# Prologue weight loading and projection pacing, softmax key sums of the last two query blocks moved to TensorE, and reordering of the attention tail and final layer norm

A Trainium2 kernel in raw Bass for eight cores, reviewed for correctness before it was run.

## The reference

~~~python
import numpy as np
import jax
import jax.numpy as jnp
def _softmax(x, axis=-1):
    return jax.nn.softmax(x, axis=axis)
def _gelu(x):
    return jax.nn.gelu(x, approximate=True)
def _silu(x):
    return jax.nn.silu(x)
def _sigmoid(x):
    return jax.nn.sigmoid(x)
def _layernorm(x, axis=-1, eps=1e-5):
    m = jnp.mean(x, axis=axis, keepdims=True)
    v = jnp.var(x, axis=axis, keepdims=True)
    return (x - m) / jnp.sqrt(v + eps)
def _scatter_add(tgt, idx, src, axis=0):
    return tgt.at[idx].add(src)
def _segment_sum(src, seg, n):
    return jax.ops.segment_sum(src, seg, n)
kernel_name = 'mk_seq_postln_d1_jaxref_2048_823dc1'
def setup_inputs(seed: int = 0):
    np.random.seed(seed)
    _w = jnp.asarray
    def _L0_attn_setup():
        import jax, jax.numpy as jnp
        import numpy as np
        import math
        B, T, DIM, NH = (2, 2048, 2048, 16)
        HD = DIM // NH
        def rotate_half(x):
            h = x.shape[-1] // 2
            return jnp.concatenate([-x[..., h:], x[..., :h]], axis=-1)
        def rope_tables(t_len, rot_dim, base=10000.0, dtype=jnp.float32):
            inv_freq = 1.0 / base ** (jnp.arange(0, rot_dim, 2, dtype=dtype) / rot_dim)
            t = jnp.arange(t_len, dtype=dtype)
            ang = jnp.einsum('i,j->ij', t, inv_freq)
            return (jnp.sin(ang), jnp.cos(ang))
        def apply_rope(q, k, sin, cos):
            h = q.shape[-1] // 2
            q1, q2 = (q[..., :h], q[..., h:])
            k1, k2 = (k[..., :h], k[..., h:])
            sin = sin[None, None]
            cos = cos[None, None]
            q1r = q1 * cos + rotate_half(q1) * sin
            k1r = k1 * cos + rotate_half(k1) * sin
            return (jnp.concatenate([q1r, q2], axis=-1), jnp.concatenate([k1r, k2], axis=-1))
        key = jax.random.key(seed)
        ks = jax.random.split(key, 5)
        s = 1.0 / math.sqrt(DIM)
        return {'x': jax.random.normal(ks[0], (B, T, DIM), jnp.float32), 'wq': jax.random.normal(ks[1], (DIM, DIM), jnp.float32) * s, 'wk': jax.random.normal(ks[2], (DIM, DIM), jnp.float32) * s, 'wv': jax.random.normal(ks[3], (DIM, DIM), jnp.float32) * s, 'wo': jax.random.normal(ks[4], (DIM, DIM), jnp.float32) * s}
    _L0_attn_in = _L0_attn_setup()
    def _L0_ffn_setup():
        import jax, jax.numpy as jnp
        import numpy as np
        DIM = 2048
        HID = 5632
        ZERO_POINT = 128.0
        def _qlinear(x, wq, scale):
            W = (wq.astype(jnp.float32) - ZERO_POINT) * scale[:, None]
            return jnp.einsum('bsd,hd->bsh', x, W)
        key = jax.random.key(seed)
        ks = jax.random.split(key, 7)
        B, S = (4, 2048)
        sg = jax.random.uniform(ks[1], (HID,)) * (0.02 / np.sqrt(DIM)) + 0.0001
        su = jax.random.uniform(ks[3], (HID,)) * (0.02 / np.sqrt(DIM)) + 0.0001
        sd = jax.random.uniform(ks[5], (DIM,)) * (0.02 / np.sqrt(HID)) + 0.0001
        return {'x': jax.random.normal(ks[0], (B, S, DIM), dtype=jnp.float32), 'wq_gate': jax.random.randint(ks[2], (HID, DIM), 0, 256, dtype=jnp.int32), 's_gate': sg, 'wq_up': jax.random.randint(ks[4], (HID, DIM), 0, 256, dtype=jnp.int32), 's_up': su, 'wq_down': jax.random.randint(ks[6], (DIM, HID), 0, 256, dtype=jnp.int32), 's_down': sd}
    _L0_ffn_in = _L0_ffn_setup()
    _d = {
        "L0_attn_x": _L0_attn_in["x"],
        "L0_attn_wq": _L0_attn_in["wq"],
        "L0_attn_wk": _L0_attn_in["wk"],
        "L0_attn_wv": _L0_attn_in["wv"],
        "L0_attn_wo": _L0_attn_in["wo"],
        "L0_ffn_wq_gate": _L0_ffn_in["wq_gate"],
        "L0_ffn_s_gate": _L0_ffn_in["s_gate"],
        "L0_ffn_wq_up": _L0_ffn_in["wq_up"],
        "L0_ffn_s_up": _L0_ffn_in["s_up"],
        "L0_ffn_wq_down": _L0_ffn_in["wq_down"],
        "L0_ffn_s_down": _L0_ffn_in["s_down"],
    }
    _x0 = _d["L0_attn_x"]
    _d["L0_attn_x"] = jax.random.normal(jax.random.fold_in(jax.random.key(seed), 1), (8, 2048, 2048), dtype=_x0.dtype)
    del _x0
    return _d
def reference(L0_attn_x, L0_attn_wq, L0_attn_wk, L0_attn_wv, L0_attn_wo, L0_ffn_wq_gate, L0_ffn_s_gate, L0_ffn_wq_up, L0_ffn_s_up, L0_ffn_wq_down, L0_ffn_s_down):
    def _L0_attn_ref(x, wq, wk, wv, wo):
        import jax, jax.numpy as jnp
        import numpy as np
        import math
        B, T, DIM, NH = (2, 2048, 2048, 16)
        HD = DIM // NH
        def rotate_half(x):
            h = x.shape[-1] // 2
            return jnp.concatenate([-x[..., h:], x[..., :h]], axis=-1)
        def rope_tables(t_len, rot_dim, base=10000.0, dtype=jnp.float32):
            inv_freq = 1.0 / base ** (jnp.arange(0, rot_dim, 2, dtype=dtype) / rot_dim)
            t = jnp.arange(t_len, dtype=dtype)
            ang = jnp.einsum('i,j->ij', t, inv_freq)
            return (jnp.sin(ang), jnp.cos(ang))
        def apply_rope(q, k, sin, cos):
            h = q.shape[-1] // 2
            q1, q2 = (q[..., :h], q[..., h:])
            k1, k2 = (k[..., :h], k[..., h:])
            sin = sin[None, None]
            cos = cos[None, None]
            q1r = q1 * cos + rotate_half(q1) * sin
            k1r = k1 * cos + rotate_half(k1) * sin
            return (jnp.concatenate([q1r, q2], axis=-1), jnp.concatenate([k1r, k2], axis=-1))
        b, t, c = x.shape
        def proj(w):
            return (x @ w.T).reshape(b, t, NH, HD).transpose(0, 2, 1, 3)
        q, k, v = (proj(wq), proj(wk), proj(wv))
        sin, cos = rope_tables(t, HD, dtype=x.dtype)
        q, k = apply_rope(q, k, sin, cos)
        att = jnp.einsum('bhqd,bhkd->bhqk', q, k) * (1.0 / math.sqrt(HD))
        att = jax.nn.softmax(att, axis=-1)
        y = jnp.einsum('bhqk,bhkd->bhqd', att, v)
        y = y.transpose(0, 2, 1, 3).reshape(b, t, c)
        return y @ wo.T
    def _L0_ffn_ref(x, wq_gate, s_gate, wq_up, s_up, wq_down, s_down):
        import jax, jax.numpy as jnp
        import numpy as np
        DIM = 2048
        HID = 5632
        ZERO_POINT = 128.0
        def _qlinear(x, wq, scale):
            W = (wq.astype(jnp.float32) - ZERO_POINT) * scale[:, None]
            return jnp.einsum('bsd,hd->bsh', x, W)
        gate = _qlinear(x, wq_gate, s_gate)
        gate = jax.nn.silu(gate)
        up = _qlinear(x, wq_up, s_up)
        return _qlinear(gate * up, wq_down, s_down)
    x = L0_attn_x
    x = _layernorm(x + _L0_attn_ref(x, L0_attn_wq, L0_attn_wk, L0_attn_wv, L0_attn_wo), axis=-1)
    x = _layernorm(x + _L0_ffn_ref(x, L0_ffn_wq_gate, L0_ffn_s_gate, L0_ffn_wq_up, L0_ffn_s_up, L0_ffn_wq_down, L0_ffn_s_down), axis=-1)
    return x
~~~

## The kernel before

This version passed the check below.

Parts that the change does not touch are left out, as marked.

~~~python
import math
import numpy as np
import ml_dtypes
import concourse.bass as bass
import concourse.mybir as mybir
from concourse.bass_utils import run_bass_kernel_spmd
F32 = mybir.dt.float32
BF16 = mybir.dt.bfloat16
I32 = mybir.dt.int32
AF = mybir.ActivationFunctionType
AL = mybir.AluOpType
bfdt = ml_dtypes.bfloat16
T = 2048
D = 2048
NH = 16
HD = 128
HID = 5632
NT = 16
NDI = 16
NHT = 44
NG = 11
NM = 4 * NH
NU = 8 * NM
C_SHIFT = 24.0
ASCL = 1.0 / math.sqrt(HD)
EPS = 1e-5
ARENA_F32_COLS = 53120
KB = 1024
OFF_XT = 0
OFF_WO = 64 * KB
OFF_QT = 96 * KB
OFF_KT = 104 * KB
OFF_V = 112 * KB
OFF_VTS = 120 * KB
OFF_W = 124 * KB
OFF_P = 144 * KB
OFF_COS = 160 * KB
OFF_GTB = 164 * KB
OFF_RT1 = 168 * KB
OFF_RT2 = 170 * KB
OFF_ACC = 176 * KB
OFF_ACCB = 184 * KB
OFF_LROW = 186 * KB
OFF_RB = 190 * KB
OFF_YST = 194 * KB
OFF_YU = 197 * KB
NW = 5
NP = 8
OFF_YTB = 0
OFF_X1T = 32 * KB
OFF_ROU = 144 * KB
OFF_XRS = 160 * KB
OFF_X1O = 176 * KB
OFF_GU = (192 * KB, 0, 8 * KB)
OFF_GS = 16 * KB
OFF_XC = 24 * KB
OFF_HT = 64 * KB
OFF_WD = 152 * KB
OFF_SD = 168 * KB
OFF_RR = 176 * KB
OFF_R = (32 * KB, 40 * KB, 48 * KB, 56 * KB, 192 * KB, 0, 8 * KB, 16 * KB)
OFF_C = 204 * KB
OFF_ONB = OFF_C
OFF_SG = OFF_C + 256
OFF_SU = OFF_C + 432
OFF_LQ = OFF_C + 624
OFF_RLQ = OFF_C + 656
OFF_BST = OFF_C + 704
OFF_MV = OFF_C + 896
OFF_SDV = OFF_C + 912
OFF_RS = OFF_C + 920
OFF_NM = OFF_C + 928
# ... lines 73 to 77 left out
def build_program():
    nc = bass.Bass("TRN2", target_bir_lowering=False)
    x_h = nc.dram_tensor("x", [T, D], F32, kind="ExternalInput").ap()
    xT_h = nc.dram_tensor("xT_c", [NDI, 128, 2048], F32, kind="ExternalInput").ap()
    wq_h = nc.dram_tensor("wq_c", [NH, 128, D], F32, kind="ExternalInput").ap()
    wk_h = nc.dram_tensor("wk_c", [NH, 128, D], F32, kind="ExternalInput").ap()
    wv_h = nc.dram_tensor("wv_c", [NH, 128, D], F32, kind="ExternalInput").ap()
    wo_h = nc.dram_tensor("wo_T", [D, D], F32, kind="ExternalInput").ap()
    wg_h = nc.dram_tensor("wg_c", [NHT, 128, 2048], I32, kind="ExternalInput").ap()
    wu_h = nc.dram_tensor("wu_c", [NHT, 128, 2048], I32, kind="ExternalInput").ap()
    wd_h = nc.dram_tensor("wd_c", [4 * NG, 128, 2048], I32, kind="ExternalInput").ap()
    sg_h = nc.dram_tensor("sg_c", [128, NHT], F32, kind="ExternalInput").ap()
    su_h = nc.dram_tensor("su_c", [128, NHT], F32, kind="ExternalInput").ap()
    sd_h = nc.dram_tensor("sd_b", [128, 2048], F32, kind="ExternalInput").ap()
    out_h = nc.dram_tensor("out", [T, D], F32, kind="ExternalOutput").ap()
    y_sp = nc.dram_tensor("y_sp", [NH, 128, T], BF16, kind="Internal").ap()
    rl_sp = nc.dram_tensor("rl_sp", [NM, 512], F32, kind="Internal").ap()
    x1f = nc.dram_tensor("x1f", [T, D], F32, kind="Internal").ap()
    x1t_sp = nc.dram_tensor("x1t_sp", [8, 128, D], BF16, kind="Internal").ap()
    r_sp = nc.dram_tensor("r_sp", [T // 2, D], F32, kind="Internal").ap()
# ... lines 98 to 105 left out
    AB = nc.alloc_sbuf_tensor("AB", [128, ARENA_F32_COLS], F32)
    PS = nc.alloc_psum_tensor("PS", [128, 4096], F32)
# ... lines 108 to 110 left out
    def bf16(off_b, p, cols):
        return AB.ap()[0:p, off_b // 4: off_b // 4 + cols // 2].bitcast(BF16)
    def bank(b, n=1):
        return ps_ap[:, b * 512:(b + n) * 512]
    XT = bf16(OFF_XT, 128, NDI * 2048)
    QT = [bf16(OFF_QT + i * 4096, 128, 2048) for i in range(2)]
    KT = [bf16(OFF_KT + i * 4096, 128, 2048) for i in range(2)]
    V = [bf16(OFF_V + i * 4096, 128, 2048) for i in range(2)]
    VTS = bf16(OFF_VTS, 128, 2048)
    W = [bf16(OFF_W + i * 4096, 128, 2048) for i in range(NW)]
    P = [bf16(OFF_P + i * 2048, 128, 1024) for i in range(NP)]
    COS = bf16(OFF_COS, 64, 2048)
    GTB = bf16(OFF_GTB, 64, 2048)
    RT1 = [bf16(OFF_RT1 + i * 1024, 64, 512) for i in range(2)]
    RT2 = [bf16(OFF_RT2 + i * 1024, 64, 512) for i in range(2)]
    ACC = [f32(OFF_ACC + i * 4096, 128, 1024) for i in range(2)]
    ACCB = [bf16(OFF_ACCB + i * 1024, 128, 512) for i in range(2)]
    LROW = [f32(OFF_LROW + i * 2048, 1, 512) for i in range(2)]
    LQ = [f32(OFF_LQ + i * 16, 128, 4) for i in range(2)]
    RLQ = [f32(OFF_RLQ + i * 16, 128, 4) for i in range(2)]
    RB = [f32(OFF_RB + i * 2048, 128, 512) for i in range(2)]
    YST = [bf16(OFF_YST + i * 1024, 128, 512) for i in range(3)]
    YU = [f32(OFF_YU + i * 2048, 128, 512) for i in range(3)]
    ONB = bf16(OFF_ONB, 128, 128)
    def x_block(di, c):
        x0 = (c // 2) * NDI * 1024 + di * 1024 + (c % 2) * 512
        return XT[:, x0:x0 + 512]
    YTB = [bf16(OFF_YTB + i * 16 * KB, 128, NH * 512) for i in range(2)]
    WO = [bf16(OFF_WO + y * 4096, 128, 2048) for y in range(8)] + [W[3], W[4], W[0], W[1], QT[0], KT[0], VTS, V[0]]
# ... lines 140 to 142 left out
    TS = [V[1], W[2]]
    XRS = [f32(OFF_XRS + i * 8192, 128, 2048) for i in range(2)]
    ROU = [f32(OFF_ROU + i * 8192, 128, 2048) for i in range(2)]
    X1O = [f32(OFF_X1O + i * 8192, 128, 2048) for i in range(2)]
    BST = [f32(OFF_BST + i * 96, 128, 24) for i in range(2)]
    MV = [f32(OFF_MV + i * 8, 128, 2) for i in range(2)]
    SDV = [f32(OFF_SDV + i * 4, 128, 1) for i in range(2)]
    RS = [f32(OFF_RS + i * 4, 128, 1) for i in range(2)]
    NMR = [f32(OFF_NM + i * 4, 128, 1) for i in range(2)]
    HT = bf16(OFF_HT, 128, NHT * 1024)
    GW = [bf16(OFF_GU[i], 128, 2048) for i in range(3)]
    UW = [bf16(OFF_GU[i] + 4096, 128, 2048) for i in range(3)]
    GS = [f32(OFF_GS + i * 4096, 128, 1024) for i in range(2)]
    WD = ([bf16(OFF_WD + i * 4096, 128, 2048) for i in range(4)] + [bf16(OFF_RR + i * 4096, 128, 2048) for i in range(4)]
          + [bf16(OFF_GS + i * 4096, 128, 2048) for i in range(2)])
    SDB = f32(OFF_SD, 128, 2048)
    RR = [f32(OFF_RR + i * 2048, 128, 512) for i in range(8)]
    T2 = [f32(OFF_RR + i * 8192, 128, 2048) for i in range(2)]
    XC = [f32(OFF_XC + i * 2048, 128, 512) for i in range(4)]
    R = [f32(OFF_R[i], 128, 2048) for i in range(8)]
    SGC = f32(OFF_SG, 128, NHT)
    SUC = f32(OFF_SU, 128, NHT)
# ... lines 165 to 167 left out
    RS2 = [f32(OFF_RS2 + i * 32, 128, 8) for i in range(2)]
    NM2 = [f32(OFF_NM2 + i * 32, 128, 8) for i in range(2)]
    def sem(name):
        return nc.alloc_semaphore(name)
    c_tab = sem("c_tab")
    xt_ld = [sem(f"xt_ld{i}") for i in range(NDI)]
    wp_ld = [sem(f"wp_ld{i}") for i in range(2)]
    w_ld = [sem(f"w_ld{i}") for i in range(NW)]
    wo_ld = [sem(f"wo_ld{i}") for i in range(8)]
    pe_pro = sem("pe_pro"); pe_job = sem("pe_job"); pe_s = sem("pe_s"); pe_pv = sem("pe_pv"); pe_l = sem("pe_l")
    act_pro = sem("act_pro"); act_job = sem("act_job"); act_exp = sem("act_exp"); act_l = sem("act_l"); act_yu = sem("act_yu")
    dve_pro = sem("dve_pro"); dve_rp = sem("dve_rp"); dve_rope = sem("dve_rope")
    dve_acc = sem("dve_acc"); dve_r = sem("dve_r"); dve_y = sem("dve_y")
    vt_ld = [sem(f"vt_ld{i}") for i in range(4)]
    lq_ld = [sem(f"lq_ld{i}") for i in range(2)]
# ... lines 183 to 205 left out
    def kinds_freed(h):
        return "KVQ" if h < 2 or h >= 10 else "VKQ"
    def jobs_of(h):
        if h == 1:
            return [(h, k, c) for k in "VQ" for c in range(4)]
        if h < 10:
            return [(h, k, c) for k in "VKQ" for c in range(4)]
        return ([(h, "K", c) for c in range(4)] + [(h, "Q", 0)] + [(h, "V", c) for c in range(4)]
                + [(h, "Q", c) for c in range(1, 4)])
    W_PIECES = ((0, 8), (8, NDI))
    def w_loaded(wi):
        return 16 * (wi // NW + (1 if wi % NW == 4 else 0))
    JOBS = [j for h in range(1, NH) for j in jobs_of(h)]
    NJ = len(JOBS)
    JOB_NO = {j: n for n, j in enumerate(JOBS)}
    W_NO = {(h, k): 3 * h + n for h in range(NH) for n, k in enumerate(kinds_freed(h))}
    W_OF = {n: hk for hk, n in W_NO.items()}
    def filled(s):
        if s <= 480:
            return s * (16 * NJ - 40) // 480
        return 16 * NJ - 40 + min(40, 4 * min(s - 480, 2) + 2 * max(0, s - 482))
    def slot_of_end(n):
        return next(s for s in range(NU) if filled(s + 1) >= 16 * n + 16)
    JOB_SLOT = [slot_of_end(n) for n in range(NJ)]
    ROPE_PRO = ([(0, "K", c) for c in (0, 1)] + [(0, "Q", c) for c in (0, 1)],
                [(0, "K", c) for c in (2, 3)] + [(0, "Q", c) for c in (2, 3)])
    ROPE_AT = {s: [] for s in range(NU + 1)}
# ... lines 233 to 235 left out
        if j[1] != "V":
            ROPE_AT[JOB_SLOT[n] + 1].append(j)
    ROPES = ROPE_PRO[0] + ROPE_PRO[1] + [j for s in range(NU + 1) for j in ROPE_AT[s]]
    ROPE_NO = {j: n for n, j in enumerate(ROPES)}
    def wd_buf(gi):
        return (0, 1, 2, 3, 8, 9)[gi % 6] if gi < 4 * NG else (gi - 4 * NG) % 8
    def y_stored(m, i):
        return 16 * len([q for q in range(m + 1) if q % 3 == i and q not in (60, 61)])
    with nc.Block() as blk:
        @blk.sync
        def _(s_):
            s_.dma_start(out=COS, in_=cos_h.ap()).then_inc(c_tab, 16)
            s_.dma_start(out=GTB, in_=g_h.ap()).then_inc(c_tab, 16)
            s_.dma_start(out=ONB, in_=ones_h.ap()).then_inc(c_tab, 16)
            s_.dma_start(out=SGC, in_=sg_h).then_inc(c_tab, 16)
            s_.dma_start(out=SUC, in_=su_h).then_inc(c_tab, 16)
            def v_transpose(h, c):
                s_.dma_start_transpose(
                    V[h % 2][:, c * 512:(c + 1) * 512].rearrange("p (b t) -> p b t", b=4),
                    VTS[:, c * 512:(c + 1) * 512]).then_inc(vt_ld[c], 16)
            s_.wait_ge(act_pro, 1)
            v_transpose(0, 0)
            v_transpose(0, 1)
            s_.wait_ge(act_pro, 3)
            v_transpose(0, 2)
            v_transpose(0, 3)
            for s in range(NU + 28):
                k = s % 8
                for h in range(1, NH):
                    for c in range(4):
                        n = JOB_NO[h, "V", c]
                        if max(JOB_SLOT[n] + 1, 32 * (h - 1)) == s:
                            s_.wait_ge(act_job, n + 1)
                            if h >= 2:
                                s_.wait_ge(pe_pv, 32 * (h - 1))
                            v_transpose(h, c)
                m = (s - 14) // 8
                if k == 6 and 0 <= m < NM:
                    s_.wait_ge(act_l, m + 1)
                    if m >= 2:
                        s_.wait_ge(dve_r, m - 1)
                    s_.dma_start(out=LQ[m % 2], in_=LROW[m % 2]).then_inc(lq_ld[m % 2], 16)
                m = (s - 21) // 8
                if k == 5 and 0 <= m < NM:
# ... lines 280 to 283 left out
                if k == 7 and 0 <= m < NM:
                    s_.wait_ge(rl_st[m % 2], 16 * (m // 2 + 1))
                    if m >= 2:
                        s_.wait_ge(dve_y, m - 1)
                    s_.dma_start(out=RB[m % 2],
                                 in_=rl_sp[m:m + 1, :].to_broadcast([128, 512])).then_inc(rb_ld[m % 2], 16)
                m = (s - 30) // 8
                if k == 6 and 0 <= m < 60:
                    s_.wait_ge(dve_y, m + 1)
                    s_.dma_start(out=y_sp[m // 4][:, (m % 4) * 512:(m % 4 + 1) * 512],
                                 in_=YST[m % 3]).then_inc(y_st[m % 3], 16)
                if s == 500:
                    s_.wait_ge(pe_job, NJ)
                    for i in range(3):
                        s_.wait_ge(y_st[i], y_stored(56, i))
                    s_.dma_start(out=YTB[0][:, 0:15 * 512].rearrange("p (h t) -> p h t", h=15),
                                 in_=y_sp[0:15, :, 0:512].rearrange("h p t -> p h t")).then_inc(yt_ld[0], 16)
                if s == 504:
                    s_.wait_ge(dve_rope, len(ROPES))
                    for tt in range(2):
                        s_.dma_start(out=XRS[tt], in_=x_h[tt * 128:(tt + 1) * 128, :]).then_inc(x_ld[tt], 16)
            for i in range(3):
                s_.wait_ge(y_st[i], y_stored(57, i))
            s_.dma_start(out=YTB[1][:, 0:15 * 512].rearrange("p (h t) -> p h t", h=15),
                         in_=y_sp[0:15, :, 512:1024].rearrange("h p t -> p h t")).then_inc(yt_ld[1], 16)
            for m in (62, 63):
                s_.wait_ge(dve_y, m + 1)
                s_.dma_start(out=y_sp[m // 4][:, (m % 4) * 512:(m % 4 + 1) * 512],
                             in_=YST[m % 3]).then_inc(y_st[m % 3], 16)
            def x1t_store(tt):
                s_.wait_ge(ts_ld[tt % 2], 16 * ((tt - 8) // 2 + 1))
                s_.dma_start(out=x1t_sp[tt - 8], in_=TS[tt % 2]).then_inc(ts_st[tt % 2], 16)
            for tt in range(NT):
                if tt + 2 < NT:
                    s_.wait_ge(dve_ra, tt + 1)
                    s_.dma_start(out=XRS[tt % 2], in_=x_h[(tt + 2) * 128:(tt + 3) * 128, :]).then_inc(x_ld[tt % 2], 16)
                if tt in (4, 8):
                    cq = 2 if tt == 4 else 3
                    s_.wait_ge(pe_o, tt)
                    for i in range(3):
                        s_.wait_ge(y_st[i], y_stored(60 + cq, i))
                    s_.dma_start(out=YTB[cq % 2].rearrange("p (h t) -> p h t", h=NH),
                                 in_=y_sp[:, :, cq * 512:(cq + 1) * 512].rearrange("h p t -> p h t")
# ... lines 327 to 330 left out
                if tt < 8:
                    s_.dma_start_transpose(X1T_V[:, tt], X1B[tt % 2]).then_inc(x1t_ld[tt], 16)
                else:
                    if tt >= 10:
                        s_.wait_ge(ts_st[tt % 2], 16 * ((tt - 8) // 2))
                    s_.dma_start_transpose(TS[tt % 2].rearrange("p (d t) -> p d t", d=NDI),
                                           X1B[tt % 2]).then_inc(ts_ld[tt % 2], 16)
                if tt >= 9:
                    x1t_store(tt - 1)
            x1t_store(NT - 1)
            s_.dma_start(out=SDB, in_=sd_h).then_inc(sd_ld, 16)
            s_.wait_ge(pe_o, NT)
            s_.wait_ge(x1f_st[0], 16 * 8)
            s_.wait_ge(x1f_st[1], 16 * 8)
            for n in range(4):
                s_.dma_start(out=XC[n], in_=x1f[n * 128:(n + 1) * 128, 0:512]).then_inc(xc_ld[n], 16)
# ... lines 347 to 402 left out
        def _(g):
            def w_load(wi):
                h, kind = W_OF[wi]
                if wi >= NW:
                    ho, ko = W_OF[wi - NW]
                    if ho == 0 or (ho, ko) == (1, "K"):
                        g.wait_ge(pe_pro, 4 + "KVQ".index(ko) + 1 if ho == 0 else 8)
                    else:
                        g.wait_ge(pe_job, max(JOB_NO[ho, ko, c] for c in range(4)) + 1)
                src = {"K": wk_h, "V": wv_h, "Q": wq_h}[kind]
                g.dma_start(out=W[wi % NW], in_=src[h]).then_inc(w_ld[wi % NW], 16)
            def first_w_load(n, a, b):
                src = (wk_h[0], wv_h[0], wq_h[0], wk_h[1])[n]
                g.dma_start(out=W[n][:, a * 128:b * 128], in_=src[:, a * 128:b * 128]
                            ).then_inc(wp_ld[W_PIECES.index((a, b))], 16)
            for i in range(NDI):
                if i in (0, 4):
                    for n in range(4):
                        first_w_load(n, *W_PIECES[i // 4])
                g.dma_start(out=XT[:, i * 2048:(i + 1) * 2048], in_=xT_h[i]).then_inc(xt_ld[i], 16)
            for wi in range(4, 3 * NH):
                if wi == 5:
                    g.wait_ge(vt_ld[2], 16)
                    g.wait_ge(vt_ld[3], 16)
                w_load(wi)
                if wi % 3 == 2 and 2 <= wi // 3 < 10:
                    y = wi // 3 - 2
                    g.dma_start(out=WO[y], in_=wo_h[y * 128:(y + 1) * 128, :]).then_inc(wo_ld[y], 16)
            for y in range(8, NH):
                if y < 12:
                    ho, ko = W_OF[3 * NH - 5 + y - 8]
                    g.wait_ge(pe_job, max(JOB_NO[ho, ko, c] for c in range(4)) + 1)
                elif y < 14:
                    g.wait_ge(pe_s, 32 * (NH - 1))
# ... lines 437 to 450 left out
            for i in range(3):
                g.wait_ge(y_st[i], y_stored(NM - 1, i))
            gu_load(0)
            g.wait_ge(pe_o, 12)
            gu_load(1)
            gu_load(2)
            for th in range(2):
# ... lines 458 to 474 left out
                for gi in range(th * 4 * NG + (4, 8)[th], (th + 1) * 4 * NG):
                    po, go = divmod(gi - (6, 8)[th], NG)
                    if gi < 6:
                        g.wait_ge(dve_ht, NHT)
                    elif go == NG - 1:
                        g.wait_ge(pe_dn, 8 * (po + 1))
                    else:
                        g.wait_ge(pe_wd, (NG - 1) * po + go + 1)
                    wd_load(gi)
        @blk.tensor
        def _(t):
            for hf in range(2):
                for pr in range(8):
                    if hf == 0 and pr in (0, 4):
                        t.wait_ge(wp_ld[pr // 4], 16 * 4)
                    t.wait_ge(xt_ld[8 * hf + pr], 16)
                    for n in range(4):
                        if hf == 1 and pr == 0:
                            if n in (0, 2):
                                t.wait_ge(dve_pro, n // 2 + 1)
                            else:
                                t.wait_ge(act_pro, n // 2 + 1)
                        for di in (2 * pr, 2 * pr + 1):
                            for c in range(2):
                                mm = t.matmul(bank(2 * n + c)[:, 0:512], W[n][:, di * 128:(di + 1) * 128],
                                              x_block(di, 2 * hf + c), start=(di == 0), stop=(di == NDI - 1))
                        if pr == 7:
                            mm.then_inc(pe_pro, 1)
            def job_matmul(n, di):
                h, kind, c = JOBS[n]
                wi = W_NO[h, kind]
                if di == 0:
                    if c == 0:
                        t.wait_ge(w_ld[wi % NW], w_loaded(wi))
                    if n < 2:
                        t.wait_ge(act_pro, 4)
                    else:
                        t.wait_ge(act_job, n - 1)
                mm = t.matmul(bank(6 + n % 2)[:, 0:512], W[wi % NW][:, di * 128:(di + 1) * 128],
                              x_block(di, c),
                              start=(di == 0), stop=(di == NDI - 1))
                if di == NDI - 1:
                    mm.then_inc(pe_job, 1)
            def scores(u):
                h, m, k = u // 32, u // 8, u % 8
                if u == 0:
                    t.wait_ge(dve_pro, 3)
                elif u == 1:
                    t.wait_ge(act_pro, 3)
                else:
                    t.wait_ge(act_exp, u - 1)
                if k == 0:
                    t.wait_ge(dve_rope, ROPE_NO[h, "Q", m % 4] + 1)
                if m % 4 == 0 and k % 2 == 0:
                    t.wait_ge(dve_rope, ROPE_NO[h, "K", k // 2] + 1)
                for kk in range(2):
                    mm = t.matmul(bank(2 * (u % 2) + kk)[:, 0:512],
                                  KT[h % 2][:, (2 * k + kk) * 128:(2 * k + kk + 1) * 128],
                                  QT[h % 2][:, (m % 4) * 512:(m % 4 + 1) * 512], start=True, stop=True)
                mm.then_inc(pe_s, 1)
            def key_sums(m):
                t.wait_ge(act_yu, m + 1)
                t.wait_ge(dve_acc, 8 * (m + 1))
                t.matmul(bank(4 + m % 2)[:, 0:512], ONB, ACCB[m % 2], start=True, stop=True).then_inc(pe_l, 1)
            scores(0)
            for s in range(NU):
                h = s // 32
                m, k = divmod(s, 8)
                if s + 1 < NU:
                    scores(s + 1)
                for f in range(filled(s), filled(s + 1)):
                    job_matmul(f // 16, f % 16)
                if k == 4 and m >= 1:
                    key_sums(m - 1)
                t.wait_ge(act_exp, s + 1)
                if k == 0:
                    if m >= 2:
                        t.wait_ge(act_l, m - 1)
                    else:
                        t.wait_ge(dve_pro, 4)
                if m % 4 == 0 and k % 2 == 0:
                    t.wait_ge(vt_ld[k // 2], 16 * (h + 1))
                for kk in range(2):
                    mm = t.matmul(bank(4 + m % 2)[:, 0:512],
                                  V[h % 2][:, (2 * k + kk) * 128:(2 * k + kk + 1) * 128],
                                  P[s % NP][:, kk * 512:(kk + 1) * 512],
                                  start=(k == 0 and kk == 0), stop=(k == 7 and kk == 1))
                mm.then_inc(pe_pv, 1)
            for tt in range(NT):
                if tt == 0:
                    t.wait_ge(act_exp, NU)
                elif tt == 1:
                    t.wait_ge(act_l, NM)
                else:
                    t.wait_ge(dve_ra, tt - 1)
                cq = tt // 4
                if tt % 4 == 0:
                    t.wait_ge(yt_ld[cq % 2], 16 * (cq // 2 + 1))
                for y in range(NH):
                    if tt == 0:
                        t.wait_ge(wo_ld[y % 8], 16 * (y // 8 + 1))
                    if tt == 0 and y == 10:
                        key_sums(NM - 1)
                    if tt in (0, 4) and y == NH - 1:
                        t.wait_ge(dve_y, 60 + cq + 1)
                    for c in range(4):
                        mm = t.matmul(bank((tt % 2) * 4 + c)[:, 0:512],
                                      YTB[cq % 2][:, y * 512 + (tt % 4) * 128:y * 512 + (tt % 4 + 1) * 128],
                                      WO[y][:, c * 512:(c + 1) * 512],
                                      start=(y == 0), stop=(y == NH - 1))
                mm.then_inc(pe_o, 1)
            for th in range(2):
                for ht in range(NHT):
# ... lines 588 to 596 left out
                    for di in range(NDI):
                        for c in range(2):
# ... lines 599 to 601 left out
                            mm = t.matmul(bank(par * 4 + c)[:, 0:512], GW[i % 3][:, di * 128:(di + 1) * 128],
                                          X1T_V[:, 4 * c:4 * c + 4, di],
                                          start=(di == 0), stop=(di == NDI - 1))
                    mm.then_inc(pe_gu, 1)
                    for di in range(NDI):
                        for c in range(2):
                            mm = t.matmul(bank(par * 4 + 2 + c)[:, 0:512], UW[i % 3][:, di * 128:(di + 1) * 128],
                                          X1T_V[:, 4 * c:4 * c + 4, di],
                                          start=(di == 0), stop=(di == NDI - 1))
                    mm.then_inc(pe_gu, 1)
                def down(p, h2, tt):
                    gi = p * NG + h2 // 4
# ... lines 614 to 616 left out
                for dc in range(4):
# ... lines 618 to 620 left out
                    for tt in range(8):
                        if dc == 0:
                            t.wait_ge(dve_ht, NHT * (th + 1) - (1 if tt < 4 else 0))
                        else:
                            t.wait_ge(dve_de, 8 * (p - 1) + tt + 1)
                        for h2 in range(4):
                            mm = down(p, h2, tt)
                    mm.then_inc(pe_wd, 1)
                    for gq in range(1, g_tail):
                        t.wait_ge(dve_wq, p * NG + gq + 1)
                        for h2 in range(4 * gq, 4 * gq + 4):
                            for tt in range(8):
                                mm = down(p, h2, tt)
                        mm.then_inc(pe_wd, 1)
                    for tt in range(8):
                        for h2 in range(4 * g_tail, NHT):
                            if tt == 0 and h2 % 4 == 0:
                                t.wait_ge(dve_wq, p * NG + h2 // 4 + 1)
                            mm = down(p, h2, tt)
                        mm.then_inc(pe_dn, 1)
        @blk.scalar
        def _(sc):
            for hf in range(2):
                sc.wait_ge(pe_pro, 4 * hf + 2)
                sc.copy(VTS[:, hf * 1024:(hf + 1) * 1024], bank(2, 2)[:, 0:1024]).then_inc(act_pro, 1)
                sc.wait_ge(pe_pro, 4 * hf + 4)
                sc.copy(KT[1][:, hf * 1024:(hf + 1) * 1024], bank(6, 2)[:, 0:1024]).then_inc(act_pro, 1)
            def expo(u):
                sc.wait_ge(pe_s, u + 1)
                if u >= NP:
                    mo, ko = divmod(u - NP, 8)
                    sc.wait_ge(pe_pv, u - NP + 1)
                    sc.wait_ge(dve_acc, 8 * mo + max(ko, 1))
                sc.activation(P[u % NP], bank(2 * (u % 2), 2)[:, 0:1024], AF.Exp,
                              bias=-C_SHIFT, scale=ASCL).then_inc(act_exp, 1)
            def y_out(m):
                sc.wait_ge(pe_pv, 8 * (m + 1))
                if m >= 3:
                    sc.wait_ge(dve_y, m - 2)
                sc.copy(YU[m % 3], bank(4 + m % 2)[:, 0:512]).then_inc(act_yu, 1)
            def sums_row(m):
                sc.wait_ge(pe_l, m + 1)
                if m >= 2:
                    sc.wait_ge(lq_ld[m % 2], 16 * (m // 2))
                sc.copy(LROW[m % 2], bank(4 + m % 2)[0:1, 0:512]).then_inc(act_l, 1)
            expo(0)
            for s in range(NU):
                m, k = divmod(s, 8)
                if s + 1 < NU:
                    expo(s + 1)
                if k == 1 and m >= 1:
                    y_out(m - 1)
                if k == 5 and m >= 1:
                    sums_row(m - 1)
                for n in range(filled(s) // 16, filled(s + 1) // 16):
# ... lines 676 to 679 left out
                    dst = {"Q": QT[h % 2], "K": KT[h % 2], "V": VTS}[kind][:, c * 512:(c + 1) * 512]
                    sc.copy(dst, bank(6 + n % 2)[:, 0:512]).then_inc(act_job, 1)
            y_out(NM - 1)
            sums_row(NM - 1)
            for tt in range(NT):
                q = tt % 2
                sc.wait_ge(dve_ag, tt + 1)
                sc.activation(SDV[q], MV[q][:, 1:2], AF.Sqrt, bias=EPS, scale=1.0).then_inc(act_sq, 1)
                sc.wait_ge(dve_nm, tt + 1)
                if tt == 0:
                    for i in range(3):
                        sc.wait_ge(y_st[i], y_stored(NM - 1, i))
                if tt >= 2:
                    sc.wait_ge(x1f_st[q], 16 * (tt // 2))
                    if tt < 10:
                        sc.wait_ge(x1t_ld[tt - 2], 16)
                    else:
                        sc.wait_ge(ts_ld[q], 16 * ((tt - 8) // 2))
                sc.activation(X1O[q], ROU[q], AF.Identity, bias=NMR[q], scale=RS[q]).then_inc(act_no, 1)
# ... lines 699 to 723 left out
        def _(v):
# ... lines 725 to 737 left out
            for hf in range(2):
                c0, c1 = hf * 1024, (hf + 1) * 1024
                v.wait_ge(pe_pro, 4 * hf + 1)
                v.tensor_copy(KT[0][:, c0:c1], bank(0, 2)[:, 0:1024]).then_inc(dve_pro, 1)
                v.wait_ge(pe_pro, 4 * hf + 3)
                v.tensor_copy(QT[0][:, c0:c1], bank(4, 2)[:, 0:1024]).then_inc(dve_pro, 1)
                if hf == 0:
                    v.wait_ge(c_tab, 16 * 5)
                v.wait_ge(dve_pro, 2 * hf + 2)
                for j in ROPE_PRO[hf]:
                    rope(j)
            def recip(m):
# ... lines 750 to 752 left out
                v.reciprocal(RLQ[m % 2], LQ[m % 2]).then_inc(dve_r, 1)
            def y_scale(m):
                v.wait_ge(act_yu, m + 1)
                v.wait_ge(rb_ld[m % 2], 16 * (m // 2 + 1))
                if m in (60, 61):
                    v.wait_ge(pe_job, NJ)
                    dst = YTB[m - 60][:, 15 * 512:16 * 512]
                else:
                    if m >= 3:
                        v.wait_ge(y_st[m % 3], y_stored(m - 3, m % 3))
                    dst = YST[m % 3]
                v.tensor_tensor(dst, YU[m % 3], RB[m % 2], AL.mult).then_inc(dve_y, 1)
            for s in range(NU + 30):
                m, k = divmod(s, 8)
                if s < NU:
                    if k == 1:
                        v.wait_ge(act_exp, s + 1)
                        if m >= 2:
                            v.wait_ge(dve_acc, 8 * (m - 1))
                        v.tensor_tensor(ACC[m % 2], P[(s - 1) % NP], P[s % NP], AL.add).then_inc(dve_acc, 1)
                    elif k >= 2:
                        v.wait_ge(act_exp, s + 1)
                        v.wait_ge(dve_acc, 8 * m + k - 1)
                        v.tensor_tensor(ACC[m % 2], ACC[m % 2], P[s % NP], AL.add).then_inc(dve_acc, 1)
                    if k == 7:
                        v.wait_ge(dve_acc, 8 * m + 7)
                        if m >= 2:
                            v.wait_ge(pe_l, m - 1)
                        v.tensor_tensor(ACCB[m % 2], ACC[m % 2][:, 0:512], ACC[m % 2][:, 512:1024],
                                        AL.add).then_inc(dve_acc, 1)
                    for j in ROPE_AT[s]:
                        if j in JOB_NO:
                            v.wait_ge(act_job, JOB_NO[j] + 1)
                        else:
                            v.wait_ge(act_pro, 4)
                        rope(j)
                if k == 4 and 20 <= s < 20 + 8 * NM:
                    recip((s - 20) // 8)
                if k == 5 and 29 <= s < 29 + 8 * NM:
                    y_scale((s - 29) // 8)
            def gu_dequant(i):
                v.wait_ge(gu_ld[i % 3], 32 * (i // 3 + 1))
                v.tensor_scalar(GW[i % 3], GW[i % 3], -128.0, None, AL.add)
                v.tensor_scalar(UW[i % 3], UW[i % 3], -128.0, None, AL.add).then_inc(dve_dq, 1)
            def wd_dequant(gi):
# ... lines 798 to 800 left out
            for tt in range(NT):
# ... lines 802 to 804 left out
                if tt >= 2:
                    v.wait_ge(act_nb, tt - 1)
                v.tensor_tensor(ROU[q], bank(q * 4, 4)[:, 0:2048], XRS[q], AL.add).then_inc(dve_ra, 1)
                v.wait_ge(dve_ra, tt + 1)
                for c in range(4):
                    v.bn_stats(BST[q][:, 6 * c:6 * c + 6], ROU[q][:, c * 512:(c + 1) * 512]).then_inc(dve_st, 1)
                v.wait_ge(dve_st, 4 * (tt + 1))
                v.bn_aggr(MV[q], BST[q]).then_inc(dve_ag, 1)
                v.wait_ge(act_sq, tt + 1)
                v.reciprocal(RS[q], SDV[q]).then_inc(dve_rs, 1)
                v.wait_ge(dve_rs, tt + 1)
                v.scalar_tensor_tensor(NMR[q], MV[q][:, 0:1], -1.0, RS[q], AL.mult, AL.mult).then_inc(dve_nm, 1)
                if tt == 14:
                    gu_dequant(0)
            gu_dequant(1)
            for th in range(2):
                for ht in range(NHT):
                    i = th * NHT + ht
                    if i == 16:
# ... lines 824 to 869 left out
                for dc in range(4):
# ... lines 871 to 883 left out
                    if p == 3:
                        for tt in range(8):
                            add_stats(3, tt)
                            aggregate(3, tt)
            def scale_of(tt):
                v.wait_ge(act_sq2, 1 + tt + 1)
                v.reciprocal(RS2[1][:, tt:tt + 1], SD2[1][:, tt:tt + 1]).then_inc(dve_r2, 1)
                v.wait_ge(dve_r2, 1 + tt + 1)
                v.scalar_tensor_tensor(NM2[1][:, tt:tt + 1], MV2[1][:, 2 * tt:2 * tt + 1], -1.0,
                                       RS2[1][:, tt:tt + 1], AL.mult, AL.mult).then_inc(dve_m2, 1)
            for tt in range(8):
                evict(7, tt)
                if tt >= 1:
                    scale_of(tt - 1)
                add_stats(7, tt)
                aggregate(7, tt)
            scale_of(7)
            v.wait_ge(dve_m2, 1 + 8)
            v.tensor_scalar(R[7][:, 0:1024], R[7][:, 0:1024], RS2[1][:, 7:8], NM2[1][:, 7:8],
                            AL.mult, AL.add).then_inc(dve_n2, 1)
    return nc
def _host_prep(inputs):
    x = np.ascontiguousarray(np.asarray(inputs["L0_attn_x"], dtype=np.float32))
# ... lines 907 to 919 left out
    shared = {
# ... lines 921 to 927 left out
        "sd_b": np.ascontiguousarray(np.tile(sd.reshape(1, 2048), (128, 1))),
# ... lines 929 to 943 left out
~~~

## The change

The change shortens the start and the tail of the attention phase. The first four weight blocks load whole, and a `PROLOGUE` schedule lets TensorE start as soon as the first two blocks arrive, with the projection jobs of later heads starting three slots later. For the last two query blocks, TensorE sums the exponentials with ones-matmuls into the projection banks 6 and 7, so the output projection no longer waits for VectorE's accumulation chain. The last two `y_scale` calls and their stores move behind the first output tiles, and the final scale computation follows each tile's statistics directly.

~~~diff
--- before.py
+++ after.py
@@ -20,8 +20,9 @@
 NHT = 44
 NG = 11
 NM = 4 * NH
 NU = 8 * NM
+SUM_PE = NM - 2
 C_SHIFT = 24.0
 ASCL = 1.0 / math.sqrt(HD)
 EPS = 1e-5
 ARENA_F32_COLS = 53120
@@ -170,9 +171,8 @@
     def sem(name):
         return nc.alloc_semaphore(name)
     c_tab = sem("c_tab")
     xt_ld = [sem(f"xt_ld{i}") for i in range(NDI)]
-    wp_ld = [sem(f"wp_ld{i}") for i in range(2)]
     w_ld = [sem(f"w_ld{i}") for i in range(NW)]
     wo_ld = [sem(f"wo_ld{i}") for i in range(8)]
     pe_pro = sem("pe_pro"); pe_job = sem("pe_job"); pe_s = sem("pe_s"); pe_pv = sem("pe_pv"); pe_l = sem("pe_l")
     act_pro = sem("act_pro"); act_job = sem("act_job"); act_exp = sem("act_exp"); act_l = sem("act_l"); act_yu = sem("act_yu")
@@ -211,19 +211,19 @@
         if h < 10:
             return [(h, k, c) for k in "VKQ" for c in range(4)]
         return ([(h, "K", c) for c in range(4)] + [(h, "Q", 0)] + [(h, "V", c) for c in range(4)]
                 + [(h, "Q", c) for c in range(1, 4)])
-    W_PIECES = ((0, 8), (8, NDI))
-    def w_loaded(wi):
-        return 16 * (wi // NW + (1 if wi % NW == 4 else 0))
+    PROLOGUE = ([(0, (0, 1), 0), (0, (0, 1), 1), (0, (2,), 0), (0, (2,), 1), (0, (0, 1, 2), 2), (0, (0, 1, 2), 3)]
+                + [(0, (3,), pr) for pr in range(4)] + [(0, (0, 1, 2, 3), pr) for pr in range(4, 8)]
+                + [(1, (0, 1, 2, 3), pr) for pr in range(8)])
     JOBS = [j for h in range(1, NH) for j in jobs_of(h)]
     NJ = len(JOBS)
     JOB_NO = {j: n for n, j in enumerate(JOBS)}
     W_NO = {(h, k): 3 * h + n for h in range(NH) for n, k in enumerate(kinds_freed(h))}
     W_OF = {n: hk for hk, n in W_NO.items()}
     def filled(s):
         if s <= 480:
-            return s * (16 * NJ - 40) // 480
+            return max(0, s - 3) * (16 * NJ - 40) // 477
         return 16 * NJ - 40 + min(40, 4 * min(s - 480, 2) + 2 * max(0, s - 482))
     def slot_of_end(n):
         return next(s for s in range(NU) if filled(s + 1) >= 16 * n + 16)
     JOB_SLOT = [slot_of_end(n) for n in range(NJ)]
@@ -238,8 +238,10 @@
     ROPES = ROPE_PRO[0] + ROPE_PRO[1] + [j for s in range(NU + 1) for j in ROPE_AT[s]]
     ROPE_NO = {j: n for n, j in enumerate(ROPES)}
     def wd_buf(gi):
         return (0, 1, 2, 3, 8, 9)[gi % 6] if gi < 4 * NG else (gi - 4 * NG) % 8
+    def l_bank(m):
+        return bank((6 if m >= SUM_PE else 4) + m % 2)
     def y_stored(m, i):
         return 16 * len([q for q in range(m + 1) if q % 3 == i and q not in (60, 61)])
     with nc.Block() as blk:
         @blk.sync
@@ -305,12 +307,8 @@
             for i in range(3):
                 s_.wait_ge(y_st[i], y_stored(57, i))
             s_.dma_start(out=YTB[1][:, 0:15 * 512].rearrange("p (h t) -> p h t", h=15),
                          in_=y_sp[0:15, :, 512:1024].rearrange("h p t -> p h t")).then_inc(yt_ld[1], 16)
-            for m in (62, 63):
-                s_.wait_ge(dve_y, m + 1)
-                s_.dma_start(out=y_sp[m // 4][:, (m % 4) * 512:(m % 4 + 1) * 512],
-                             in_=YST[m % 3]).then_inc(y_st[m % 3], 16)
             def x1t_store(tt):
                 s_.wait_ge(ts_ld[tt % 2], 16 * ((tt - 8) // 2 + 1))
                 s_.dma_start(out=x1t_sp[tt - 8], in_=TS[tt % 2]).then_inc(ts_st[tt % 2], 16)
             for tt in range(NT):
@@ -336,8 +334,13 @@
                     s_.dma_start_transpose(TS[tt % 2].rearrange("p (d t) -> p d t", d=NDI),
                                            X1B[tt % 2]).then_inc(ts_ld[tt % 2], 16)
                 if tt >= 9:
                     x1t_store(tt - 1)
+                if tt < 2:
+                    m = NM - 2 + tt
+                    s_.wait_ge(dve_y, m + 1)
+                    s_.dma_start(out=y_sp[m // 4][:, (m % 4) * 512:(m % 4 + 1) * 512],
+                                 in_=YST[m % 3]).then_inc(y_st[m % 3], 16)
             x1t_store(NT - 1)
             s_.dma_start(out=SDB, in_=sd_h).then_inc(sd_ld, 16)
             s_.wait_ge(pe_o, NT)
             s_.wait_ge(x1f_st[0], 16 * 8)
@@ -410,16 +413,11 @@
                     else:
                         g.wait_ge(pe_job, max(JOB_NO[ho, ko, c] for c in range(4)) + 1)
                 src = {"K": wk_h, "V": wv_h, "Q": wq_h}[kind]
                 g.dma_start(out=W[wi % NW], in_=src[h]).then_inc(w_ld[wi % NW], 16)
-            def first_w_load(n, a, b):
-                src = (wk_h[0], wv_h[0], wq_h[0], wk_h[1])[n]
-                g.dma_start(out=W[n][:, a * 128:b * 128], in_=src[:, a * 128:b * 128]
-                            ).then_inc(wp_ld[W_PIECES.index((a, b))], 16)
             for i in range(NDI):
-                if i in (0, 4):
-                    for n in range(4):
-                        first_w_load(n, *W_PIECES[i // 4])
+                for wi in {0: (0, 1), 2: (2,), 4: (3,)}.get(i, ()):
+                    w_load(wi)
                 g.dma_start(out=XT[:, i * 2048:(i + 1) * 2048], in_=xT_h[i]).then_inc(xt_ld[i], 16)
             for wi in range(4, 3 * NH):
                 if wi == 5:
                     g.wait_ge(vt_ld[2], 16)
@@ -482,31 +480,30 @@
                         g.wait_ge(pe_wd, (NG - 1) * po + go + 1)
                     wd_load(gi)
         @blk.tensor
         def _(t):
-            for hf in range(2):
-                for pr in range(8):
-                    if hf == 0 and pr in (0, 4):
-                        t.wait_ge(wp_ld[pr // 4], 16 * 4)
-                    t.wait_ge(xt_ld[8 * hf + pr], 16)
-                    for n in range(4):
-                        if hf == 1 and pr == 0:
-                            if n in (0, 2):
-                                t.wait_ge(dve_pro, n // 2 + 1)
-                            else:
-                                t.wait_ge(act_pro, n // 2 + 1)
-                        for di in (2 * pr, 2 * pr + 1):
-                            for c in range(2):
-                                mm = t.matmul(bank(2 * n + c)[:, 0:512], W[n][:, di * 128:(di + 1) * 128],
-                                              x_block(di, 2 * hf + c), start=(di == 0), stop=(di == NDI - 1))
-                        if pr == 7:
-                            mm.then_inc(pe_pro, 1)
+            for hf, which, pr in PROLOGUE:
+                t.wait_ge(xt_ld[8 * hf + pr], 16)
+                for n in which:
+                    if hf == 0 and pr == 0:
+                        t.wait_ge(w_ld[n], 16)
+                    if hf == 1 and pr == 0:
+                        if n in (0, 2):
+                            t.wait_ge(dve_pro, n // 2 + 1)
+                        else:
+                            t.wait_ge(act_pro, n // 2 + 1)
+                    for di in (2 * pr, 2 * pr + 1):
+                        for c in range(2):
+                            mm = t.matmul(bank(2 * n + c)[:, 0:512], W[n][:, di * 128:(di + 1) * 128],
+                                          x_block(di, 2 * hf + c), start=(di == 0), stop=(di == NDI - 1))
+                    if pr == 7:
+                        mm.then_inc(pe_pro, 1)
             def job_matmul(n, di):
                 h, kind, c = JOBS[n]
                 wi = W_NO[h, kind]
                 if di == 0:
                     if c == 0:
-                        t.wait_ge(w_ld[wi % NW], w_loaded(wi))
+                        t.wait_ge(w_ld[wi % NW], 16 * (wi // NW + 1))
                     if n < 2:
                         t.wait_ge(act_pro, 4)
                     else:
                         t.wait_ge(act_job, n - 1)
@@ -534,20 +531,28 @@
                 mm.then_inc(pe_s, 1)
             def key_sums(m):
                 t.wait_ge(act_yu, m + 1)
                 t.wait_ge(dve_acc, 8 * (m + 1))
-                t.matmul(bank(4 + m % 2)[:, 0:512], ONB, ACCB[m % 2], start=True, stop=True).then_inc(pe_l, 1)
+                t.matmul(l_bank(m)[:, 0:512], ONB, ACCB[m % 2], start=True, stop=True).then_inc(pe_l, 1)
             scores(0)
             for s in range(NU):
                 h = s // 32
                 m, k = divmod(s, 8)
                 if s + 1 < NU:
                     scores(s + 1)
                 for f in range(filled(s), filled(s + 1)):
                     job_matmul(f // 16, f % 16)
-                if k == 4 and m >= 1:
+                if k == 4 and 1 <= m <= SUM_PE:
                     key_sums(m - 1)
                 t.wait_ge(act_exp, s + 1)
+                if m >= SUM_PE:
+                    if k == 0:
+                        t.wait_ge(act_job, NJ)
+                    for kk in range(2):
+                        mm = t.matmul(l_bank(m)[:, 0:512], ONB, P[s % NP][:, kk * 512:(kk + 1) * 512],
+                                      start=(k == 0 and kk == 0), stop=(k == 7 and kk == 1))
+                    if k == 7:
+                        mm.then_inc(pe_l, 1)
                 if k == 0:
                     if m >= 2:
                         t.wait_ge(act_l, m - 1)
                     else:
@@ -572,10 +577,8 @@
                     t.wait_ge(yt_ld[cq % 2], 16 * (cq // 2 + 1))
                 for y in range(NH):
                     if tt == 0:
                         t.wait_ge(wo_ld[y % 8], 16 * (y // 8 + 1))
-                    if tt == 0 and y == 10:
-                        key_sums(NM - 1)
                     if tt in (0, 4) and y == NH - 1:
                         t.wait_ge(dve_y, 60 + cq + 1)
                     for c in range(4):
                         mm = t.matmul(bank((tt % 2) * 4 + c)[:, 0:512],
@@ -649,9 +652,10 @@
                 sc.wait_ge(pe_s, u + 1)
                 if u >= NP:
                     mo, ko = divmod(u - NP, 8)
                     sc.wait_ge(pe_pv, u - NP + 1)
-                    sc.wait_ge(dve_acc, 8 * mo + max(ko, 1))
+                    if mo < SUM_PE:
+                        sc.wait_ge(dve_acc, 8 * mo + max(ko, 1))
                 sc.activation(P[u % NP], bank(2 * (u % 2), 2)[:, 0:1024], AF.Exp,
                               bias=-C_SHIFT, scale=ASCL).then_inc(act_exp, 1)
             def y_out(m):
                 sc.wait_ge(pe_pv, 8 * (m + 1))
@@ -661,9 +665,9 @@
             def sums_row(m):
                 sc.wait_ge(pe_l, m + 1)
                 if m >= 2:
                     sc.wait_ge(lq_ld[m % 2], 16 * (m // 2))
-                sc.copy(LROW[m % 2], bank(4 + m % 2)[0:1, 0:512]).then_inc(act_l, 1)
+                sc.copy(LROW[m % 2], l_bank(m)[0:1, 0:512]).then_inc(act_l, 1)
             expo(0)
             for s in range(NU):
                 m, k = divmod(s, 8)
                 if s + 1 < NU:
@@ -685,11 +689,8 @@
                 q = tt % 2
                 sc.wait_ge(dve_ag, tt + 1)
                 sc.activation(SDV[q], MV[q][:, 1:2], AF.Sqrt, bias=EPS, scale=1.0).then_inc(act_sq, 1)
                 sc.wait_ge(dve_nm, tt + 1)
-                if tt == 0:
-                    for i in range(3):
-                        sc.wait_ge(y_st[i], y_stored(NM - 1, i))
                 if tt >= 2:
                     sc.wait_ge(x1f_st[q], 16 * (tt // 2))
                     if tt < 10:
                         sc.wait_ge(x1t_ld[tt - 2], 16)
@@ -764,18 +765,20 @@
                 v.tensor_tensor(dst, YU[m % 3], RB[m % 2], AL.mult).then_inc(dve_y, 1)
             for s in range(NU + 30):
                 m, k = divmod(s, 8)
                 if s < NU:
-                    if k == 1:
+                    if m >= SUM_PE:
+                        pass
+                    elif k == 1:
                         v.wait_ge(act_exp, s + 1)
                         if m >= 2:
                             v.wait_ge(dve_acc, 8 * (m - 1))
                         v.tensor_tensor(ACC[m % 2], P[(s - 1) % NP], P[s % NP], AL.add).then_inc(dve_acc, 1)
                     elif k >= 2:
                         v.wait_ge(act_exp, s + 1)
                         v.wait_ge(dve_acc, 8 * m + k - 1)
                         v.tensor_tensor(ACC[m % 2], ACC[m % 2], P[s % NP], AL.add).then_inc(dve_acc, 1)
-                    if k == 7:
+                    if k == 7 and m < SUM_PE:
                         v.wait_ge(dve_acc, 8 * m + 7)
                         if m >= 2:
                             v.wait_ge(pe_l, m - 1)
                         v.tensor_tensor(ACCB[m % 2], ACC[m % 2][:, 0:512], ACC[m % 2][:, 512:1024],
@@ -787,9 +790,9 @@
                             v.wait_ge(act_pro, 4)
                         rope(j)
                 if k == 4 and 20 <= s < 20 + 8 * NM:
                     recip((s - 20) // 8)
-                if k == 5 and 29 <= s < 29 + 8 * NM:
+                if k == 5 and 29 <= s < 29 + 8 * (NM - 2):
                     y_scale((s - 29) // 8)
             def gu_dequant(i):
                 v.wait_ge(gu_ld[i % 3], 32 * (i // 3 + 1))
                 v.tensor_scalar(GW[i % 3], GW[i % 3], -128.0, None, AL.add)
@@ -813,8 +816,10 @@
                 v.wait_ge(act_sq, tt + 1)
                 v.reciprocal(RS[q], SDV[q]).then_inc(dve_rs, 1)
                 v.wait_ge(dve_rs, tt + 1)
                 v.scalar_tensor_tensor(NMR[q], MV[q][:, 0:1], -1.0, RS[q], AL.mult, AL.mult).then_inc(dve_nm, 1)
+                if tt < 2:
+                    y_scale(NM - 2 + tt)
                 if tt == 14:
                     gu_dequant(0)
             gu_dequant(1)
             for th in range(2):
@@ -892,13 +897,11 @@
                 v.scalar_tensor_tensor(NM2[1][:, tt:tt + 1], MV2[1][:, 2 * tt:2 * tt + 1], -1.0,
                                        RS2[1][:, tt:tt + 1], AL.mult, AL.mult).then_inc(dve_m2, 1)
             for tt in range(8):
                 evict(7, tt)
-                if tt >= 1:
-                    scale_of(tt - 1)
                 add_stats(7, tt)
                 aggregate(7, tt)
-            scale_of(7)
+                scale_of(tt)
             v.wait_ge(dve_m2, 1 + 8)
             v.tensor_scalar(R[7][:, 0:1024], R[7][:, 0:1024], RS2[1][:, 7:8], NM2[1][:, 7:8],
                             AL.mult, AL.add).then_inc(dve_n2, 1)
     return nc
~~~

## The check

The check is the build for the chip, then a run in the instruction-level simulator with its race detector on. The run must end, and the outputs must be finite and agree with the reference within bounds. The ways it can end:

A. it passes
B. a data race: two accesses to the same memory (SBUF, PSUM or DRAM) that nothing orders, a PSUM bank conflict among them
C. a semaphore race: a wait that different increments can meet, or an increment or clear that is not ordered with a wait and can change what the wait sees
D. deadlock or hang: instructions wait on each other for ever, whether the build finds the cycle, the simulator stops, or the run times out
E. NaN or inf turns up in an output or on the way
F. wrong values: finite, but they differ from the reference by more than the check allows
G. a read of memory that was never written or still holds another tile's data, or an access out of bounds
H. the build refuses the kernel: no space, an operand or instruction that the hardware rules do not allow, or a check of the builder such as low-precision accumulation
I. the chip stops the program with an error

## The review, before the run

**Prologue.** `w_load(0..3)` fills W[0..3], and each `w_ld[n]` reaches 16. Every `n` first appears in `PROLOGUE` with `pr == 0`, where `t.wait_ge(w_ld[n], 16)` guards it. Each `n` sees `di` 0 to 15 in order in its own bank pair, so `start` and `stop` hold. `pe_pro` still counts 1–4 and then 5–8 in order of `n`. The block `wi = 5` reloads W[0] after `pe_pro >= 5` and raises `w_ld[0]` to 32, which matches `16 * (wi // NW + 1)`. Safe.

**Pacing.** NJ is 8 + 8·12 + 6·12 = 176, so there are 2816 job matmuls. `filled(480)` is 477·2776//477 = 2776, as before. For head 14, Q0 ends near slot 434 and V near slot 445, ahead of use at 448. For head 15, K ends at slot 464 and V at slot 478, ahead of use at 480. Safe.

**P buffers.** `expo(u)` drops the `dve_acc` wait only for `mo >= 62`, where VectorE no longer reads P. The `pe_pv` wait covers the ones-matmuls, because they precede the PV matmuls on TensorE, and the Trainium skill's TensorE page says matmuls complete in program order. `dve_acc` ends at 8·62 = 496, and the largest remaining wait is 496, in `key_sums(61)`. Safe.

**`pe_l` and `act_l`.** `key_sums(61)` runs at s = 500. Block 62 increments `pe_l` at s = 503 and block 63 at s = 511, so the order matches `sums_row`. Output tile 1 reuses banks 4–7 after `act_l >= NM`, which covers both `y_out` and `sums_row` reads. These counts are sound, provided the slots are reached.

**Banks 6 and 7, the least trusted place.** The projection jobs use `bank(6 + n % 2)`, and blocks 62 and 63 now put their sums in the same banks. The guard is, for `m >= SUM_PE`:

`if k == 0: t.wait_ge(act_job, NJ)`

It first executes at m = 62, k = 0, which is s = 496. The tail of `filled` is `16 * NJ - 40 + min(40, 4 * min(s - 480, 2) + 2 * max(0, s - 482))`:
- `filled(496)` = 2776 + 8 + 28 = 2812
- `filled(497)` = 2814
- `filled(498)` = 2816

Slot 496 therefore issues matmuls 2812 and 2813, which are `di` 12 and 13 of job 175, `(15, "Q", 3)`. Matmuls 2814 and 2815 belong to slot 497. Only `di == NDI - 1`, matmul 2815, increments `pe_job` for that job.

At slot 496 TensorE asks for `act_job >= 176`. ScalarE makes the 176th increment by copying job 175 out of bank 7. That copy sits in its slot 497, where `filled(s + 1) // 16` first reaches 176, and it needs the finished product.

The two missing matmuls stand behind the wait in TensorE's own in-order stream. `act_job` can reach at most 175. No other shown code increments it, and the `JOB_NO + 1` waits in sync and VectorE confirm one increment per job.

TensorE never leaves slot 496. ScalarE, VectorE and the DMA queues then run dry. This depends on no timing. Job 174, the last user of bank 6, is complete by slot 489, so block 62 needs only 175. The full NJ is reachable at block 63, s = 504.

**Tail after that point.** `y_scale(62)` reads RB[0], which X1O[1] overlaps. ScalarE writes X1O[1] only after `dve_nm >= 2`, later in VectorE's order. `gu_load(0)` waits for all `y_st`, which covers the late YST stores. Output tile 8 needs the reload of `YTB[0]`, which sync issues at tt = 4, after storing blocks 62 and 63 at tt 0 and 1. `scale_of(tt)` directly after `aggregate` now precedes `evict(7, tt + 1)`, which writes another `R` buffer than the one `normalise(tt)` works on. No second fault found.

**Earlier faults.** Nothing before slot 496 shows a race or an unwritten read. Numerics are benign: bf16 P against ones in fp32 PSUM.

Chances: A 3%, B 2%, C 1%, D 92%, E 0.5%, F 0.5%, G 0.5%, H 0.5%, I 0%.

Forecast: D.

## The result

The version deadlocked.

~~~text
DeadlockException: Deadlock detected!
simulate(): machine quiescent with 5 timeline(s) still parked — deadlock:
  core 0 I-1398: parked on SemWait { wait: SyncWait { sync_type: semaphore, id: 180, ant_name: Some("act_no"), wait_mode: sem_ge_imm, wait_value: Some(3), wait_reg: None }, receive_overhead_ns: 8 }
  core 0 I-21317: parked on SemWait { wait: SyncWait { sync_type: semaphore, id: 132, ant_name: Some("pe_s"), wait_mode: sem_ge_imm, wait_value: Some(499), wait_reg: None }, receive_overhead_ns: 4 }
  core 0 I-24585: parked on SemWait { wait: SyncWait { sync_type: semaphore, id: 136, ant_name: Some("act_job"), wait_mode: sem_ge_imm, wait_value: Some(176), wait_reg: None }, receive_overhead_ns: 11 }
  core 0 I-830: parked on SemWait { wait: SyncWait { sync_type: semaphore, id: 131, ant_name: Some("pe_job"), wait_mode: sem_ge_imm, wait_value: Some(176), wait_reg: None }, receive_overhead_ns: 0 }
  core 0 I-8575: parked on SemWait { wait: SyncWait { sync_type: semaphore, id: 136, ant_name: Some("act_job"), wait_mode: sem_ge_imm, wait_value: Some(176), wait_reg: None }, receive_overhead_ns: 12 }
  Core 0: PE waits for ACT, ACT waits for PE.
  Core 0: PE is stuck at I-8575 (EventSemaphore, just before kernel.py:551): act_job (Sem136) is 175 and must be >= 176. ACT I-21325 (TensorCopy, kernel.py:685) would add 1, but comes 8 instructions after I-21317, where ACT is stuck.
  Core 0: ACT is stuck at I-21317 (EventSemaphore, just before kernel.py:658): pe_s (Sem132) is 498 and must be >= 499. PE I-8583 (Matmult, kernel.py:528) would add 1, but comes 8 instructions after I-8575, where PE is stuck; 13 more instructions would add to it.
  Core 0: DVE is stuck at I-24585 (EventSemaphore, just before kernel.py:734): act_job (Sem136) is 175 and must be >= 176. ACT I-21325 (TensorCopy, kernel.py:685) would add 1, but comes 8 instructions after I-21317, where ACT is stuck.
  Core 0: PL is stuck at I-1398 (EventSemaphore, just after kernel.py:441): act_no (Sem180) is 0 and must be >= 3. ACT I-21388 (Activation, kernel.py:699) would add 1, but comes 71 instructions after I-21317, where ACT is stuck; 15 more instructions would add to it.
  Core 0: SP is stuck at I-830 (EventSemaphore, just after kernel.py:290): pe_job (Sem131) is 175 and must be >= 176. PE I-8585 (Matmult, kernel.py:510) would add 1, but comes 10 instructions after I-8575, where PE is stuck.
~~~

## The repair

A later version passed the same check. Against the failing version:

~~~diff
--- before.py
+++ after.py
@@ -540,19 +540,19 @@
                 if s + 1 < NU:
                     scores(s + 1)
                 for f in range(filled(s), filled(s + 1)):
                     job_matmul(f // 16, f % 16)
                 if k == 4 and 1 <= m <= SUM_PE:
                     key_sums(m - 1)
                 t.wait_ge(act_exp, s + 1)
                 if m >= SUM_PE:
                     if k == 0:
-                        t.wait_ge(act_job, NJ)
+                        t.wait_ge(act_job, NJ - 1 + m - SUM_PE)
                     for kk in range(2):
                         mm = t.matmul(l_bank(m)[:, 0:512], ONB, P[s % NP][:, kk * 512:(kk + 1) * 512],
                                       start=(k == 0 and kk == 0), stop=(k == 7 and kk == 1))
                     if k == 7:
                         mm.then_inc(pe_l, 1)
                 if k == 0:
                     if m >= 2:
                         t.wait_ge(act_l, m - 1)
                     else:
~~~

## Why

The fault is the guard in front of the new ones-matmuls on TensorE, `if k == 0: t.wait_ge(act_job, NJ)`, under `if m >= SUM_PE:`. NJ is 8 + 8·12 + 6·12 = 176, and SUM_PE is 62. The guard first runs at m = 62, k = 0, which is slot 496. It demands that all 176 projection jobs have been copied out of PSUM.

The last job is not yet fully issued there. The tail of `filled` gives 2812 at 496, 2814 at 497 and 2816 at 498. Job 175 consists of matmuls 2800 to 2815, so slot 496 issues 2812 and 2813, and slot 497 issues 2814 and 2815.

In code order, TensorE runs as follows:
- Slot 496: `scores(497)`, matmuls 2812 and 2813, the wait for `act_exp`, the guard, the ones-matmuls and the PV matmuls.
- Slot 497: `scores(498)`, then matmuls 2814 and 2815.

ScalarE runs `expo(497)` in slot 496. In slot 497 it runs `expo(498)`, then `y_out(61)`, then the copy of job 175 that raises `act_job` to 176.

TensorE is therefore parked at the guard with `act_job` at 175. ScalarE is parked at `sc.wait_ge(pe_s, u + 1)` for u = 498, which needs 499 while `pe_s` is 498. The copy TensorE wants lies behind ScalarE's wait, and `scores(498)`, which ScalarE wants, lies behind TensorE's guard.

The message gives the same distances. From the guard at I-8575, the visible code counts two ones-matmuls, the `act_l` wait, two PV matmuls, the `act_exp` wait and the two score matmuls. That ends at I-8583, the named `pe_s` increment. Matmuls 2814 and 2815 follow, and I-8585 is the named `pe_job` increment.

A second edge closes the same loop. Even if ScalarE got past `expo(498)`, job 175 would lack its last two matmuls.

The other three parked engines are consequences:
- VectorE wants `act_job` 176. This fits the RoPE of job 175, whose wait is `JOB_NO[j] + 1`.
- Sync wants `pe_job` 176, which fits `s_.wait_ge(pe_job, NJ)` at s = 500.
- GpSimd wants `act_no` 3, which ScalarE produces only in the output phase. That wait is in lines left out.

The repair changes one expression to `NJ - 1 + m - SUM_PE`, which is 175 for block 62 and 176 for block 63. Jobs use `bank(6 + n % 2)`, so job 174 is the last job to use bank 6 and job 175 the last to use bank 7. Block 62 sums into bank 6 and block 63 into bank 7.

Job 174 ends at matmul 2799, in slot 489, and its copy brings `act_job` to 175 before slot 496. Job 175 ends in slot 497, so 176 is reachable by slot 504, where block 63 starts. Each block now waits for the last job copy out of its own bank. This is a cure, not a silencing: the bank handover is still guarded, and the repaired version passed with the race detector on.

The rest of the change stands unaltered in the passing version: `PROLOGUE`, whole weight loads, the new first branch of `filled`, the dropped `dve_acc` wait, the moved `y_scale` and stores, and `scale_of`. None of it causes the deadlock. The tail branch of `filled` was not changed at all.

Finishing `filled` by slot 496 would also break the cycle by the same arithmetic (not run). The evidence does not show what happens with the guard removed (not run).

## On a chip

The kernel would hang on a chip too, since each of the two semaphore waits sits in front of the only increments that could satisfy the other. This rests on the code's order and on the Trainium skill: its TensorE page says matmuls keep program order and only weight loads are pulled ahead, and its "Debugging Trainium Hangs" page lists unsatisfiable semaphore waits as a cause of hangs. No chip run is shown.

## The review in hindsight

The review was right. The deciding step was evaluating `filled` at the exact slot of the new guard: "Slot 496 therefore issues matmuls 2812 and 2813", with 2814 and 2815 left for slot 497 behind the wait. From that it stated that "`act_job` can reach at most 175", which is the value the tool printed. It also noted that "block 62 needs only 175" and that the full count is reachable at block 63, which are the two values of the repair.

One edge was left out. The review gave the missing matmuls as the reason the copy cannot happen. ScalarE actually stopped earlier, at `expo(498)`, because `scores(498)` is also behind the guard. The line `expo(s + 1)`, which stands before the copies in ScalarE's slot, shows this. It does not alter the verdict.

## What to carry to other kernels

When a new wait asks for the final count of a paced job stream, evaluate the pacing function at the very slot of the wait, and check that the last job's instructions stand before it in the waiting engine's own stream. Then do the same on the producing engine: look for a wait ahead of the increment that depends on the first engine moving on. When alternating banks are taken over by a new user, work out for each bank which count covers every earlier access to it by another engine, and check whether the count of the whole stream can be reached at that point at all.
